# A change to a kernel

A Trainium2 kernel in raw Bass. Each change is traced through the code before it is run; then its result is given, and at the end why.

## The inputs

From the reference program:

~~~python
kernel_name = 'mk_gnn_resnorm_d2_gnn_r8_6b9563'
~~~

The reference program's inputs, by name, type and shape:

~~~text
x: float32 [6250, 96]
src: int32 [206250]
dst: int32 [206250]
edge_attr_4: float32 [206250, 4]
L0_gnn_W_node: float32 [96, 96]
L0_gnn_b_node: float32 [96]
L0_gnn_g_node: float32 [96]
L0_gnn_beta_node: float32 [96]
L0_gnn_W_edge: float32 [4, 96]
L0_gnn_b_edge: float32 [96]
L0_gnn_g_edge: float32 [96]
L0_gnn_beta_edge: float32 [96]
L0_gnn_W_msg: float32 [288, 96]
L0_gnn_b_msg: float32 [96]
L0_gnn_g_msg: float32 [96]
L0_gnn_beta_msg: float32 [96]
L1_gnn_W: float32 [3, 96, 96]
L1_gnn_att_src: float32 [3, 4, 24]
L1_gnn_att_dst: float32 [3, 4, 24]
L1_gnn_bias: float32 [3, 96]
~~~

## The kernel

This version passes the check below. Parts that the changes do not touch are left out, as marked.

~~~python
from contextlib import ExitStack
import concourse.bass as bass
from concourse import mybir
ALU = mybir.AluOpType
ACT = mybir.ActivationFunctionType
AX = mybir.AxisListType
F32 = mybir.dt.float32
I32 = mybir.dt.int32
BF16 = mybir.dt.bfloat16
P = 128
N, E, D, DE = 6250, 206250, 96, 4
LAYERS, H = 3, 4
C = D // H
EPS = 1e-5
SLOPE = 0.2
GAIN = 1 / SLOPE - 1
TPG = 7
GE = P * TPG
NG = -(-E // GE)
EPAD = NG * GE
NT = -(-N // P)
NPAD = NT * P
RING = 8
RING_M = 32
TOLD_M = 16
IDX_M = 4
CHUNK = 8
CHUNKS_A_GROUP = 13
NC = -(-NG // CHUNK)
IW = CHUNK * TPG
LAG = 4
LAG_M = 28
PACE_M = RING_M + RING_M // 8
WA = 32
NWA = NPAD // WA
SPARE_A = 2
TW = D + 1 + H
WX = TW + H
MW = D + 1
ROW_A = D + 4
TBW = WA + 4
PARTS = [(0, 0), (1, 0), (2, 0), (0, 1), (1, 1), (0, 2)]
KE = len(PARTS) * DE
KD = KE + 2
DIGIT = 7
QUADS_A = [[("row", -4), ("row", -3), ("row", -2), ("row", -1)],
           [("row", 0), ("row", 1), ("ready", 0), ("ready", 1)],
           [("table", 0), ("table", 1), ("slot", 0), ("slot", 1)],
           [("row", 0), ("row", 1), ("table", 0), ("table", 1)],
           [("table", -3), ("table", -2), None, None],
           [("slot", -3), ("slot", -2), None, None]]
QUADS_M = [[("ready", -1), ("ready", 0), ("ready", 1), ("slot_m", -1)],
           [("slot_m", 0), ("window", 0), ("window", 1), ("shift", 0)],
           [("shift", 1), ("node", -2), ("node", -1), None],
           [("edges", 2), ("edges", 3), ("node", 2), ("node", 3)],
           [("edges", 0), ("edges", 1), ("node", 0), ("node", 1)]]
LISTW = 64
AT_A, AT_M = 0, 4 * len(QUADS_A)
TOP = EPAD
BACK, STEPS_AT = 4, 8
PAIRS = NG * NWA // 2 + 2
LIST = -(-PAIRS // P) * P
CH = 512
FULL = E // CH
SPAN = 8
SURE = 4
KG = -(-NG // P)
MASKED = -1e30
# ... lines 69 to 75 stand in the diff
            return ctx.enter_context(nc.sbuf_tensor(name, shape, dt))
        def dram(name, shape, dt=F32):
            return nc.dram_tensor(name, shape, dt).ap()
        names = []
        def sem(name):
            names.append(name)
            return ctx.enter_context(nc.semaphore(name))
        table_m = dram("table_m", (NPAD, D))
        table_a = dram("table_a", (NPAD, TW))
        steps = dram("steps", (LIST, LISTW), I32)
        table_b = dram("table_b", (NPAD + WA, D))
        edge_parts = dram("edge_parts", (KD, EPAD), BF16)
        iota = sb("iota", [P, 2 * P])
        part = sb("part", [P, 1])
        part_i = sb("part_i", [P, 4], I32)
        ident = sb("ident", [P, P])
        ones = sb("ones", [P, P])
        dstf = sb("dstf", [P, (NG + 1) * TPG])
        ctl = sb("ctl", [1, 8], I32)
        ends = sb("ends", [1, NG], I32)
        select = sb("select", [P, WA, TBW])
        base_w = sb("base_w", [P, NWA + 1])
        pshift = sb("pshift", [P, WA])
        idx = sb("idx", [P, IDX_M, IW], I32)
        store = sb("store", [P, RING * TPG * TW + (NWA + SPARE_A) * ROW_A])
        rows = store[:, 0:RING * TPG * TW].rearrange("p (r j c) -> p r j c", r=RING, j=TPG)
        XT = sb("XT", [D + 1, NPAD + WA])
        xn = sb("xn", [P, NT, D])
        big = store[:, RING * TPG * TW:]
        w_all = sb("w_all", [D + 1, LAYERS, WX])
        bias_all = sb("bias_all", [D, LAYERS])
        w_l = sb("w_l", [D + 1, WX])
        bias_l = sb("bias_l", [D, 1])
        small = sb("small", [P, 64])
        rowsb = sb("rowsb", [P, 8, D])
        work = sb("work", [P, 8008])
        lnst = sb("lnst", [P, NT, 6])
        lnmv = sb("lnmv", [P, NT, 2])
        lnr = sb("lnr", [P, NT])
        ps = ctx.enter_context(nc.psum_tensor("ps", [P, 8, 512], F32))
        def bank(b, rows_, cols):
            return ps[0:rows_, b, 0:cols]
        s_e, s_dsti, s_we, s_cols, s_xw, s_late, s_ctl, s_xmem, s_xin = (
            sem(n) for n in ("s_e", "s_dsti", "s_we", "s_cols", "s_xw", "s_late", "s_ctl", "s_xmem", "s_xin"))
        s_iota = sem("s_iota")
        s_const = sem("s_const")
        s_v = sem("s_v")
        s_a = sem("s_a")
        s_p = sem("s_p")
        s_q = sem("s_q")
        wt = dict(
            Wn=sb("sWn", [D, D]), W1=sb("sW1", [D, D]), W2=sb("sW2", [D, D]), W3=sb("sW3", [D, D]),
 cols=sb("cols", [D, 8]),
            We6=sb("sWe6", [KE, D]), We_b=sb("sWe_b", [KE, D], BF16), We_dst=sb("sWe_dst", [KD, P], BF16),
            WT=sb("sWT", [D, LAYERS, D]), att=sb("att", [D, LAYERS, 2 * H]),
        )
        cols = wt["cols"]
        node_fix = sb("node_fix", [D + 1, D])
        sum_fix = sb("sum_fix", [D + 1, D])
        def split(dve, counted, v, parts):
            for k, p in enumerate(parts):
# ... lines 137 to 153 left out
        dst_c, dst_d = (store[:, 0:RING * TPG * TW][:, k * DSEG:(k + 1) * DSEG].bitcast(I32) for k in range(2))
# ... lines 155 to 158 left out
        lo_hi_i = sb("lohi", [P, 2 * KG], I32)
# ... lines 160 to 166 left out
        got_i = work[:, 6144 + LISTW:6144 + 2 * LISTW].bitcast(I32)
        FIELDS = ("q", "group", "base", "ready", "slot", "slot_m", "edges", "row", "table", "window", "shift", "node")
        of = {f: work[:, 5120 + 8 * k:5120 + 8 * k + STEPS_AT] for k, f in enumerate(FIELDS)}
        INTS = ("group", "ring", "ring_m", "base", "window", "table")
        int_of = {f: work[:, 5632 + 8 * k:5632 + 8 * k + STEPS_AT].bitcast(I32) for k, f in enumerate(INTS)}
# ... lines 172 to 179 left out
        lift = sb("lift", [D, P])
# ... lines 181 to 191 left out
        def load(eng, to, of, counted):
            eng.dma_start(to, of).then_inc(counted, 16)
        spare_w = work[0:KE, 1700:1700 + D]
        with nc.Block() as block:
            @block.sync
            def _(sp):
                dsti = work[:, 0:NG * TPG].bitcast(I32)
                load(sp, e_all, edge_view(edgeT), s_e)
                load(sp, dsti, dstg, s_dsti)
                load(sp, dst_c, dst.rearrange("(p n) -> p n", p=P), s_dst)
                with nc.allow_non_contiguous_dma(reason="columns of channels"):
                    for k in range(len(PARTS)):
                        load(sp, wt["We6"][k * DE:(k + 1) * DE, :], We, s_we)
                    for k, v in enumerate((bn, gn, betan, be, ge, betae, gm, betam)):
# ... lines 206 to 209 left out
                for e in range(3):
                    sp.wait_ge(s_split, 1 + 2 * e)
                    for k, (of_e, _) in enumerate(PARTS):
# ... lines 213 to 220 left out
                chunks = sp.value_load(ctl[0:1, 1:2], min_val=1, max_val=LIST // P)
                with sp.Fori(0, chunks) as c:
                    sp.wait_ge(s_rec, c + 1)
                    sp.dma_start(steps[bass.ds(c * P, P), :], got_i).then_inc(s_sent, 16)
# ... lines 225 to 228 left out
            def _(pool):
# ... lines 230 to 235 left out
            def _(act):
                load(act, XT[0:D, 0:NPAD], xT, s_xw)
                for k in range(2):
                    load(act, wt[f"W{k + 1}"][:], Wm[k * D:(k + 1) * D, :], s_xw)
                load(act, wt["Wn"][:], Wn, s_late)
                load(act, wt["W3"][:], Wm[2 * D:3 * D, :], s_late)
                with nc.allow_non_contiguous_dma(reason="columns of channels"):
# ... lines 243 to 265 left out
            def _(pe):
# ... lines 267 to 303 left out
                for b in range(NB):
# ... lines 305 to 307 left out
                    pe.matmul(bank(2 + b % 2, D, n), wt["Wn"][:], XT[0:D, b * 512:b * 512 + n],
                              start=True, stop=True).then_inc(s_n, 1)
            @block.vector
            def _(dve):
# ... lines 312 to 345 left out
                for k, (of_digit, by, op) in enumerate(zip(digits, (DIGIT, (1 << DIGIT) - 1), (ALU.arith_shift_right, ALU.bitwise_and))):
# ... lines 347 to 352 left out
                dve.tensor_copy(dstf[:, TPG:], work[:, 0:NG * TPG].bitcast(I32)).then_inc(s_const, 1)
# ... lines 354 to 402 left out
                dve.sem_inc(s_ctl, 1)
                link(dve.tensor_scalar(small[:, 26:27], part[:], 2.0, float(-BACK), ALU.mult, ALU.add))
                link(dve.tensor_scalar(of["q"], iota[:, 0:STEPS_AT], small[:, 26:27], None, ALU.add))
                link(dve.memset(got, 0.0))
                dve.wait_ge(s_we, 16 * len(PARTS))
                we = wt["We6"][:]
                for v in (1, 2):
                    lead = DE * min(k for k, (_, w) in enumerate(PARTS) if w == v)
                    link(dve.tensor_copy(wt["We_b"][:], we))
                    link(dve.tensor_scalar(small[0:KE, 2 + v:3 + v], part[0:KE, :], float(lead), None, ALU.is_ge))
                    link(dve.tensor_scalar(spare_w, wt["We_b"][:], small[0:KE, 2 + v:3 + v], None, ALU.mult))
                    link(dve.tensor_tensor(we, we, spare_w, ALU.subtract))
                dve.tensor_copy(wt["We_dst"][0:KE, 0:D], we)
                def over_groups(v):
                    return v.unsqueeze(2).broadcast_to([P, STEPS_AT, NG])
                def over_steps(v):
                    return v.unsqueeze(1).broadcast_to([P, STEPS_AT, NG])
                chunks = dve.value_load(ctl[0:1, 1:2], min_val=1, max_val=LIST // P)
                with dve.Fori(0, chunks) as c:
                    n = 0
                    def link(ins):
                        nonlocal n
                        n += 1
                        ins.then_inc(s_l, 1)
                        dve.wait_ge(s_l, OPS * c + n)
                    OPS = 15
                    link(dve.tensor_tensor(hit, over_steps(endv[:, 0, :]), over_groups(of["q"]), ALU.is_le))
                    link(dve.tensor_reduce(of["group"], hit, AX.X, ALU.add))
                    link(dve.tensor_tensor(hit, over_steps(iota[:, 0:NG]), over_groups(of["group"]), ALU.is_equal))
                    link(dve.tensor_tensor(hit, hit, over_steps(endv[:, 1, :]), ALU.mult))
                    link(dve.tensor_reduce(of["base"], hit, AX.X, ALU.add))
                    link(dve.scalar_tensor_tensor(of["base"], of["q"], float(WA), of["base"], ALU.mult, ALU.add))
                    dve.tensor_scalar(of["group"], of["group"], float(NG - 1), None, ALU.min)
                    link(dve.tensor_scalar(of["base"], of["base"], float(NPAD), 0.0, ALU.min, ALU.max))
                    dve.tensor_copy(int_of["group"], of["group"])
                    link(dve.tensor_copy(int_of["base"], of["base"]))
                    dve.tensor_scalar(int_of["ring"], int_of["group"], RING - 1, None, ALU.bitwise_and)
                    dve.tensor_scalar(int_of["ring_m"], int_of["group"], RING_M - 1, None, ALU.bitwise_and)
                    dve.tensor_scalar(int_of["window"], int_of["base"], 5, None, ALU.arith_shift_right)
                    link(dve.tensor_scalar(int_of["table"], int_of["base"], WA - 1, None, ALU.bitwise_and))
                    for f, of_int in (("window", "window"), ("table", "table"), ("shift", "table")):
                        dve.tensor_copy(of[f], int_of[of_int])
                    dve.tensor_copy(of["node"], of["base"])
                    dve.tensor_copy(of["slot_m"], int_of["ring_m"])
                    link(dve.tensor_copy(of["slot"], int_of["ring"]))
                    dve.tensor_scalar(of["edges"], of["group"], float(GE), None, ALU.mult)
                    dve.tensor_scalar(of["ready"], of["group"], 1.0, float(TPG), ALU.add, ALU.mult)
                    dve.tensor_scalar(of["row"], of["window"], float(ROW_A), None, ALU.mult)
                    link(dve.tensor_scalar(of["slot_m"], of["slot_m"], float(TPG * D), None, ALU.mult))
                    dve.tensor_scalar(of["slot"], of["slot"], float(TPG * TW), None, ALU.mult)
                    link(dve.tensor_scalar(of["table"], of["table"], float(TBW), None, ALU.mult))
                    for k, entry in enumerate(e for quad in (*QUADS_A, *QUADS_M) for e in quad):
                        if entry:
                            f, d = entry
                            last = dve.tensor_copy(got[:, k:k + 1], of[f][:, d + BACK:d + BACK + 1])
                    link(last)
                    link(dve.tensor_copy(got_i, got))
                    dve.sem_inc(s_rec, 1)
                    link(dve.tensor_scalar(of["q"], of["q"], float(2 * P), None, ALU.add))
                    assert n == OPS
                    dve.wait_ge(s_sent, 16 * c + 16)
                dve.wait_ge(s_w, 1)
                got_w = ps[0:D, 4, 256:256 + LAYERS * 2 * H].rearrange("p (l k h) -> p l k h", l=LAYERS, k=2)
# ... lines 466 to 472 stand in the diff
            eng.wait_ge(counted, register)
        sp_wanted, dve_wanted, pe_wanted = (e.alloc_register(f"wanted{k}") for k, e in enumerate((nc.sync, nc.vector, nc.tensor)))
        most = PAIRS - 2
        bounds = dict(row=(0, NWA * ROW_A), ready=(TPG, NG * TPG), window=(0, NWA), table=(0, (WA - 1) * TBW),
                      slot=(0, (RING - 1) * TPG * TW), slot_m=(0, (RING_M - 1) * TPG * D), edges=(0, EPAD - GE),
                      node=(0, NPAD), shift=(0, WA - 1))
        def listed(eng, quads, at_quads, wanted, i):
            k0, k1 = wanted[0], wanted[-1] + 1
            _, values = nc.values_load_multi_w_load_instructions(
                steps[bass.ds(i, 1), at_quads + 4 * k0:at_quads + 4 * k1], engines=[eng.engine], min_val=0, max_val=TOP,
                skip_runtime_bounds_check_because="the list is made of steps within these bounds")
            return {e: nc.s_assert_within(v, *bounds[e[0]], skip_runtime_bounds_check_because=
                                          "the list is made of steps within these bounds")
                    for e, v in zip(sum(quads[k0:k1], []), values) if e}
        def take_pairs(eng, quads, at_quads, wanted, step, last_apart=False):
            pairs = SURE + eng.value_load(ctl[0:1, 0:1], min_val=NG // 2 - SURE, max_val=most - SURE)
            def told_of(i):
                return listed(eng, quads, at_quads, wanted, i) if wanted else {}
            def pair(i, told, live):
                for par in (0, 1):
                    step(2 * i + par, par, lambda lag: live(par, lag), lambda f, lag: told[f, par - lag])
            ends_told = [told_of(pairs + k) for k in range(-1 if last_apart else 0, 2)]
            pair(0, told_of(0), lambda par, lag: lag <= par)
            pair(1, told_of(1), lambda par, lag: lag <= 2 + par)
            with eng.Fori(2, pairs - 1 if last_apart else pairs) as i:
                pair(i, told_of(i), lambda par, lag: True)
            if last_apart:
                pair(pairs - 1, ends_told[0], lambda par, lag: lag >= 0)
            pair(pairs, ends_told[-2], lambda par, lag: lag > par)
            pair(pairs + 1, ends_told[-1], lambda par, lag: lag > 2 + par)
        def release(sp, g):
            _, (end,) = nc.values_load_multi_w_load_instructions(
                ends[0:1, bass.ds(g, 1)], engines=[sp.engine], min_val=1, max_val=NG * (NWA + 1),
                skip_runtime_bounds_check_because="every group has one step or more, and no more than the windows")
            wait_positive(sp, shared["done"], end, sp_wanted)
            sp.sem_inc(shared["freed"], 1)
        def edge_block(quads, at_quads, table, width, emit, passes):
# ... lines 510 to 541 stand in the diff
                            release(sp, g - LAG)
                @block.gpsimd
                def _(pool):
                    def gather(g, k, c):
                        if k % CHUNK == 0:
                            pool.wait_ge(s_idx[k // CHUNK], c * 16 + 16)
                        if not (isinstance(g, int) and g < RING):
                            pool.wait_ge(freed, g - (RING - 1))
# ... lines 550 to 556 stand in the diff
                    for g in range(2 * CHUNK):
                        gather(g, g, 0)
                        if g == 1:
                            for v in emit.cleared_within:
                                pool.sem_clear(v)
                    with pool.Fori(1, NG // (2 * CHUNK)) as i:
                        for k in range(2 * CHUNK):
                            gather(i * (2 * CHUNK) + k, k, i)
                    for g in range(NG // (2 * CHUNK) * 2 * CHUNK, NG):
                        gather(g, g % (2 * CHUNK), g // (2 * CHUNK))
                @block.vector
                def _(dve):
                    take_pairs(dve, quads, at_quads, emit.vector_quads, emit.vector(dve))
                @block.scalar
                def _(act):
                    act.preload_act_table(ACT.Exp)
                    take_pairs(act, quads, at_quads, emit.scalar_quads, emit.scalar(act))
                @block.tensor
                def _(pe):
                    take_pairs(pe, quads, at_quads, emit.tensor_quads, emit.tensor(pe))
        TAIL = E - FULL * CH
        MACRO = FULL // SPAN
        REST = FULL - MACRO * SPAN
        e_in = work[0:KE, 0:SPAN * CH].bitcast(BF16).rearrange("p (b n) -> p b n", b=2)
        relu_u = work[0:D, 4704:4704 + 4 * CH].rearrange("p (b n) -> p b n", b=4)
        RING_END = RING_M * TPG * D
        estat = store[0:D, RING_END:RING_END + (FULL + 1) * 6].rearrange("p (n s) -> p n s", s=6)
        eq = work[:, 0:2 * TPG * WA].rearrange("p (s j n) -> p s j n", s=2, j=TPG)
        uT = work[:, 448:448 + 2 * GE].rearrange("p (s e) -> p s e", s=2)
        squares = work[:, 2240:2240 + TPG * D].rearrange("p (j c) -> p j c", j=TPG)
        square_sums = work[:, 2912:2912 + D]
        group_squares = work[:, 2912 + D:2912 + 2 * D]
        weights = work[:, 4096:4096 + 2 * D].rearrange("p (s c) -> p s c", s=2)
        bias_b = work[D:, 4288:4288 + D]
        vsum = work[:, 4704:4704 + TPG * D].rearrange("p (j c) -> p j c", j=TPG)
        rr = work[:, 5376:5376 + 2 * TPG * MW].rearrange("p (s j c) -> p s j c", s=2, j=TPG)
        edges_in = work[0:KD, 6752:6752 + GE].bitcast(BF16).rearrange("p (s e) -> p s e", s=2)
        b_in = work[D:, 7648:7648 + 2 * D].rearrange("p (s c) -> p s c", s=2)
        inside = small[:, 44:44 + 2 * TPG].rearrange("p (s j) -> p s j", s=2)
        selects = select[:].rearrange("p b k -> p (b k)")
        HALVES = [(0, 4), (4, TPG)]
        def rows_of(slot):
            return rows.rearrange("p r j c -> p (r j c)")[:, bass.ds(slot, TPG * TW)].rearrange("p (j c) -> p j c", c=TW)
        def message_rows(slot):
            return store[:, bass.ds(slot, TPG * D)].rearrange("p (j c) -> p j c", c=D)
        s_ein = [sem(f"s_ein{b}") for b in range(2)]
        s_u = sem("s_u")
        s_ru = sem("s_ru")
        s_st = sem("s_st")
        s_ew = sem("s_ew")
        s_sq = sem("s_sq")
        s_nodes = sem("s_nodes")
        s_nfix = sem("s_nfix")
        s_node = sem("s_node")
        s_node_added = sem("s_node_added")
        s_clear = sem("s_clear")
        s_weights_m = sem("s_weights_m")
        s_midx = [sem(f"s_midx{k}") for k in range(IDX_M)]
        s_edges = [sem(f"s_edges{k}") for k in range(2)]
        s_bin = [sem(f"s_bin{k}") for k in range(2)]
        m_sems = {n: sem(n) for n in (
            "eq_ready", "win_ready", "eqt_ready", "u_ready", "ut_ready", "pre_ready", "v_ready",
            "rr_ready", "s_ready", "inside_ready", "squares_ready", "squares_reduced", "squares_added")}
        NODE_BANKS = [4, 5, 6, 0, 1, 2, 3]
        lift_n = sb("lift_n", [D, D + 1])
        def node_bank(b):
            return NODE_BANKS[b % len(NODE_BANKS)]
        with nc.Block() as block:
            @block.sync
            def _(sp):
                def load_chunks(i, b):
                    if not (isinstance(i, int) and i == 0):
                        sp.wait_ge(s_u, 2 * SPAN * i - SPAN + SPAN * b)
                    sp.dma_start(e_in[:, b, :],
                                 edge_parts[0:KE, bass.ds(i * (2 * SPAN * CH) + b * SPAN * CH, SPAN * CH)]).then_inc(s_ein[b], 16)
                def load_indices(c, b):
                    sp.dma_start(idx[:, b, :], src[:, bass.ds(c * IW, IW)]).then_inc(s_midx[b], 16)
# ... lines 634 to 643 left out
                sp.dma_start(xn[0:N - (NT - 1) * P, NT - 1, :], x[(NT - 1) * P:N, :]).then_inc(s_xin, 16)
# ... lines 645 to 650 left out
                def hand_over(k, half_turns):
                    sp.wait_ge(shared[f"gat{k}"], half_turns * (16 * TPG) + 16 * TPG)
                    sp.sem_inc(shared["landed"], TPG)
                for g in range(LAG_M):
                    hand_over(g % TOLD_M, g // TOLD_M)
                    if g % CHUNK == CHUNK - 1:
                        load_indices(g // CHUNK + IDX_M, g // CHUNK)
                LOOPS = (NG - LAG_M - RING_M) // RING_M
                with sp.Fori(0, LOOPS) as i:
                    for u in range(RING_M):
                        k = LAG_M + u
                        hand_over(k % TOLD_M, i * (RING_M // TOLD_M) + k // TOLD_M)
                        if k % CHUNK == CHUNK - 1:
                            load_indices(i * IDX_M + k // CHUNK + IDX_M, k // CHUNK % IDX_M)
                        release(sp, i * RING_M + u)
                for g in range(LAG_M + LOOPS * RING_M, NG):
                    hand_over(g % TOLD_M, g // TOLD_M)
                    if g % CHUNK == CHUNK - 1 and g // CHUNK + IDX_M < NC:
                        load_indices(g // CHUNK + IDX_M, g // CHUNK % IDX_M)
# ... lines 670 to 672 left out
            def _(pool):
                def gather(g, k, turn):
                    if k % CHUNK == 0:
                        pool.wait_ge(s_midx[k // CHUNK], turn * 16 + 16)
                    if not (isinstance(turn, int) and turn == 0 and k < TOLD_M):
                        pool.wait_ge(shared[f"gat{k % TOLD_M}"], (turn * (RING_M // TOLD_M) + k // TOLD_M) * (16 * TPG))
                        pool.sem_inc(shared["paced"], 1)
                    for j in range(TPG):
                        at = k % CHUNK * TPG + j
                        pool.indirect_dma_start(store[:, (k * TPG + j) * D:(k * TPG + j + 1) * D], None, table_m,
                                                bass.IndirectOffsetOnAxis(ap=idx[:, k // CHUNK, at:at + 1], axis=0)).then_inc(shared[f"gat{k % TOLD_M}"], 16)
# ... lines 684 to 692 left out
                def gather_later(i, k):
                    pool.wait_ge(shared["freed"], i * RING_M + (k - (RING_M - 1)))
# ... lines 695 to 702 left out
            def _(pe):
# ... lines 704 to 745 left out
                def edge_product(q, par):
                    pe.wait_ge(s_edges[par], q * 8 + (16 - 8 * par))
                    if not (isinstance(q, int) and q < 2):
# ... lines 749 to 754 left out
                def message_product(k, par):
# ... lines 756 to 758 left out
                    if not (isinstance(k, int) and k == 0):
# ... lines 760 to 766 left out
                def node_sums(k, par):
                    pe.wait_ge(s["rr_ready"], k + 1)
                    if not (isinstance(k, int) and k < 2):
                        pe.wait_ge(shared["done"], k - 1)
# ... lines 771 to 782 left out
            def _(act):
# ... lines 784 to 807 left out
                def load_edges(par, column):
                    act.dma_start(edges_in[:, par, :], edge_parts[:, bass.ds(column, GE)]).then_inc(s_edges[par], 16)
                def load_b(par, node):
                    act.dma_start(b_in[:, par, :], table_b[bass.ds(node, WA), :]).then_inc(s_bin[par], 16)
                act.wait_ge(s_tab_b, 16 * 2)
                first = listed(act, QUADS_M, AT_M, (4,), 0)
                for par in range(2):
                    load_edges(par, first["edges", par])
                    load_b(par, first["node", par])
                def edge_relu(q, par):
                    act.wait_ge(s["u_ready"], q + 1)
                    if not (isinstance(q, int) and q < 2):
# ... lines 820 to 822 left out
                def message(k, par):
                    act.wait_ge(s["v_ready"], k + 1)
                    if not (isinstance(k, int) and k < 2):
                        act.wait_ge(s["s_ready"], k - 1)
                    nc.scalar.activation(rr[:, par, :, 0:D], vsum, ACT.Relu).then_inc(s["rr_ready"], 1)
                def square(k, par):
                    act.wait_ge(s["rr_ready"], k + 1)
                    act.wait_ge(s["inside_ready"], k + 1)
                    if not (isinstance(k, int) and k == 0):
# ... lines 832 to 835 left out
                def step(q, par, live, at):
                    if live(0):
                        edge_relu(q, par)
                    if live(-2):
                        load_edges(par, at("edges", -2))
# ... lines 841 to 848 left out
            def _(dve):
                s = m_sems
                dve.memset(xn[:, NT - 1, :], 0.0).then_inc(s_xmem, 1)
                for b in range(NB):
                    m = min(512, N - b * 512)
# ... lines 854 to 870 left out
                with dve.Fori(0, FULL // 4) as i:
                    for j in range(4):
                        dve.wait_ge(s_ru, 4 * i + j + 1)
                        dve.bn_stats(estat[:, bass.ds(4 * i + j, 1), :].rearrange("p n s -> p (n s)"), relu_u[:, j, :]).then_inc(s_st, 1)
# ... lines 875 to 904 left out
                def accumulate(k, par, at):
                    dve.wait_ge(s["s_ready"], k + 1)
                    if isinstance(k, int) and k == 0:
                        dve.wait_ge(s_clear, 1)
                    else:
                        dve.wait_ge(shared["done"], k)
                    sums = acc_m[:, bass.ds(at("node", 2), WA)]
                    dve.tensor_tensor(sums, sums, ps[0:MW, 6 + par, 0:WA], ALU.add).then_inc(shared["done"], 1)
                def add_squares(k, par):
                    dve.wait_ge(s["squares_ready"], k + 1)
                    if not (isinstance(k, int) and k == 0):
# ... lines 916 to 919 left out
                def match_turned(q, par, at):
                    dve.wait_ge(s["u_ready"], q + 1)
                    if not (isinstance(q, int) and q < 2):
                        dve.wait_ge(s["pre_ready"], 2 * q - 2)
                    dve.tensor_scalar(uT[D:, par].rearrange("p (b n) -> p b n", b=2), ps[D:, 2 * par:2 * par + 2, 0:GE // 2],
                                      base_w[D:, bass.ds(at("window", 0), 1)], pshift[D:, bass.ds(at("shift", 0), 1)],
# ... lines 926 to 928 left out
                def match(q, par, at):
                    d = dstf[:, bass.ds(at("ready", 0), TPG)]
                    dve.scalar_tensor_tensor(eq[:, par], d.unsqueeze(2).broadcast_to([P, TPG, WA]), base_w[:, bass.ds(at("window", 0), 1)],
                                             iota[:, bass.ds(at("shift", 0), WA)].unsqueeze(1).broadcast_to([P, TPG, WA]),
# ... lines 933 to 935 left out
                def add_source(k, par, at):
                    wait_positive(dve, shared["landed"], at("ready", 1), dve_wanted)
                    if not (isinstance(k, int) and k == 0):
# ... lines 939 to 967 left out
        folded = store[:, 0:RING * TPG * TW][:, 0:NT * D].rearrange("p (t c) -> p t c", c=D)
        rden = sb("rden", [P, NWA])
# ... lines 970 to 982 left out
        def pair_of(row, column):
            return big[:, bass.ds(row, 2 * ROW_A)].rearrange("p (k c) -> p k c", k=2)[:, :, column]
        class Attention:
            sems = shared
# ... lines 987 to 996 left out
            def vector(dve):
                s = a_sems
                def accumulate(k, par, at):
                    dve.wait_ge(s["parted"], k + 1)
                    for v in range(2):
                        a = big[:, bass.ds(at("row", 4) + v * ROW_A, D + 1)]
                        last = dve.scalar_tensor_tensor(a, a, keep[:, par, v:v + 1], part_sums[:, par, v, :], ALU.mult, ALU.add)
                    last.then_inc(shared["done"], 1)
                def maximum(k, par, at):
                    dve.wait_ge(s["positive_ready"], k + 1)
                    dve.sem_inc(s["turned"], 1)
# ... lines 1008 to 1011 left out
                def mismatch(q, par, at):
                    wait_positive(dve, shared["landed"], at("ready", 0), dve_wanted)
                    if isinstance(q, int) and q == 1:
                        dve.wait_ge(s["a_ready"], 1)
                    d = dstf[:, bass.ds(at("ready", 0), TPG)].unsqueeze(2).broadcast_to([P, TPG, WA])
                    dve.scalar_tensor_tensor(ne, d, big[:, bass.ds(at("row", 0) + BASE, 1)],
                                             selects[:, bass.ds(at("table", 0), WA)].unsqueeze(1).broadcast_to([P, TPG, WA]),
                                             ALU.subtract, ALU.not_equal).then_inc(s["ne_ready"], 1)
                def mask(q, par, at):
# ... lines 1021 to 1023 left out
                    source = rows_of(at("slot", 0))[:, :, D + 1:D + 1 + H].unsqueeze(3).broadcast_to([P, TPG, H, WA])
                    dve.tensor_tensor(masked[:, par], pen.unsqueeze(2).broadcast_to([P, TPG, H, WA]), source, ALU.add).then_inc(s["a_ready"], 1)
# ... lines 1026 to 1038 left out
                def step(q, par, live, at):
# ... lines 1040 to 1044 left out
                    if live(4):
                        if not live(0):
                            dve.wait_ge(shared["done"], q - 4)
# ... lines 1048 to 1052 left out
            def scalar(act):
# ... lines 1054 to 1059 left out
                def copy_probs(k, par, at):
                    act.wait_ge(s["pt_ready"], k + 1)
                    if not (isinstance(k, int) and k < 2):
# ... lines 1063 to 1065 left out
                def exponentials(k, par, at):
                    act.wait_ge(s["shift_ready"], k + 1)
                    if not (isinstance(k, int) and k < 2):
                        act.wait_ge(shared["done"], k - 1)
# ... lines 1070 to 1072 left out
                def parts(k, par, at):
                    act.wait_ge(s["o_ready"], k + 1)
                    for v in range(2):
                        last = nc.scalar.activation(part_sums[:, par, v, :], ps[:, 6 + par, 0:D + 1], ACT.Copy,
                                                    scale=selects[:, bass.ds(at("table", 3) + WA + v, 1)])
                    last.then_inc(s["parted"], 1)
                def prepare(q, par, at):
                    if not (isinstance(q, int) and q < 2):
                        act.wait_ge(s["positive_ready"], q - 1)
                    nc.scalar.activation(both[:, par, 0:1], big[:, bass.ds(at("row", 0) + ROW_A + LOGIT, 1)], ACT.Copy,
                                         scale=selects[:, bass.ds(at("table", 0) + WA + 1, 1)]).then_inc(s["both_ready"], 1)
                    nc.scalar.activation(cur[:, par], selects[:, bass.ds(at("table", 0) + WA, 4)], ACT.Copy)
                    act.wait_ge(s["both_ready"], q + 1)
                    nc.scalar.activation(alone[:, par:par + 1], big[:, bass.ds(at("row", 0) + LOGIT, 1)], ACT.Identity,
                                         bias=both[:, par, 0:1],
                                         scale=selects[:, bass.ds(at("table", 0) + WA, 1)]).then_inc(s["alone_ready"], 1)
# ... lines 1089 to 1101 left out
            def tensor(pe):
                s = a_sems
                def turn_probs(k, par, at):
                    pe.wait_ge(s["p_ready"], k + 1)
                    if not (isinstance(k, int) and k == 0):
# ... lines 1107 to 1110 left out
                def turn_mask(q, par, at):
                    pe.wait_ge(s["a_ready"], q + 1)
                    if not (isinstance(q, int) and q < 2):
# ... lines 1114 to 1118 left out
                def weighted_sums(k, par, at):
                    pe.wait_ge(s["pts_ready"], k + 1)
                    if not (isinstance(k, int) and k < 2):
                        pe.wait_ge(shared["done"], k - 1)
# ... lines 1123 to 1152 left out
        def logits(dve, t0, t1):
            for h in range(H):
                for q in range(QUARTERS):
                    last = dve.tensor_scalar(acc[h * WA:(h + 1) * WA, QUARTERS * t0 + q:QUARTERS * t1:QUARTERS, LOGIT],
                                             stage[q * WA:(q + 1) * WA, t0:t1, TW + h], GAIN, None, ALU.mult)
# ... lines 1158 to 1188 left out
        lnshift = sb("lnshift", [P, NT])
        with nc.Block() as block:
            @block.tensor
            def _(pe):
# ... lines 1193 to 1204 left out
                def turn(b):
# ... lines 1206 to 1212 left out
                for b in range(NB + 4):
                    if b < NB:
                        add_up(b)
                    if 3 <= b < NB + 3:
                        turn(b - 3)
# ... lines 1218 to 1224 left out
            def _(act):
# ... lines 1226 to 1248 left out
            def _(dve):
# ... lines 1250 to 1256 left out
                link(dve.tensor_reduce(total, acc_m[0:D, 0:N], AX.X, ALU.add))
# ... lines 1258 to 1307 left out
            def _(pool):
# ... lines 1309 to 1321 left out
            def _(sp):
                for c in range(NCH):
                    t0, t1 = span(c)
                    sp.wait_ge(s_first, chunks[c][-1] + 1)
                    sp.dma_start(table_rows[:, t0:t1, :], stage[:, t0:t1, 0:TW]).then_inc(s_first_table, 16)
                sp.wait_ge(s_first_table, 16 * NCH)
        b_sems = {n: sem(n) for n in ("s_weights", "s_rden", "s_fold", "s_fold_pool", "s_turn", "s_x", "s_product", "s_stage", "s_table")}
        Attention.cleared_within = tuple(b_sems.values())
        with nc.Fori(0, LAYERS - 1) as l:
            edge_block(QUADS_A, AT_A, table_a, TW, Attention, l)
            with nc.Block() as block:
                @block.gpsimd
                def _(pool):
# ... lines 1335 to 1337 left out
                    for v in (*cleared, *a_sems.values()):
                        pool.sem_clear(v)
                @block.scalar
                def _(act):
                    nc.scalar.activation(bias_l[:], bias_all[:, bass.ds(l, 1)], ACT.Copy)
                    nc.scalar.activation(w_l[:], w_all[:, bass.ds(l + 1, 1), :].rearrange("p l c -> p (l c)"),
# ... lines 1344 to 1360 left out
                def _(dve):
# ... lines 1362 to 1369 left out
                def _(pe):
                    def turn(b):
# ... lines 1372 to 1380 left out
                    for b in range(NB + 1):
                        if b < NB:
                            turn(b)
# ... lines 1384 to 1389 left out
                def _(sp):
                    for c in range(NCH):
                        t0, t1 = span(c)
                        sp.wait_ge(b_sems["s_stage"], chunks[c][-1] + 1)
                        sp.dma_start(table_rows[:, t0:t1, :], stage[:, t0:t1, 0:TW]).then_inc(b_sems["s_table"], 16)
                    sp.wait_ge(b_sems["s_table"], 16 * NCH)
        edge_block(QUADS_A, AT_A, table_a, TW, Attention, LAYERS - 1)
# ... lines 1397 to 1408 left out
        with nc.Block() as block:
            @block.tensor
            def _(pe):
                pe.matmul(ps[:, 0, 0:D], ones[0:1, :], rowsb[0:1, 1, :], start=True, stop=True).then_inc(s_row, 1)
            @block.gpsimd
            def _(pool):
# ... lines 1415 to 1420 left out
                    pool.wait_ge(s_biased, 2 * c + 1)
                    pool.tensor_scalar(v, v, 0.0, None, ALU.max).then_inc(s_biased, 1)
                    pool.wait_ge(s_biased, 2 * c + 2)
                    pool.tensor_tensor(xn[:, t0:t1, :], xn[:, t0:t1, :], v, ALU.add).then_inc(s_res, 1)
            @block.scalar
            def _(act):
                nc.scalar.activation(rowsb[:, 7, 0:1], ones[:, 0:1], ACT.Sqrt)
                for c in range(NCH):
                    t0, t1 = span(c)
                    act.wait_ge(s_var5, c + 1)
                    nc.scalar.activation(lnr[:, t0:t1], lnr[:, t0:t1], ACT.Sqrt).then_inc(s_root5, 1)
                    act.wait_ge(s_scaled5, c + 1)
                    for t in range(t0, t1):
                        last = nc.scalar.activation(xn[:, t, :], xn[:, t, :], ACT.Identity, bias=lnshift[:, t:t + 1], scale=lnr[:, t:t + 1])
                    last.then_inc(s_fin, 1)
            @block.vector
            def _(dve):
                n = 0
                def link(ins):
                    nonlocal n
                    n += 1
                    ins.then_inc(s_d5, 1)
                    dve.wait_ge(s_d5, n)
                def measure(c):
                    t0, t1 = span(c)
                    dve.wait_ge(s_res, c + 1)
                    for t in range(t0, t1):
                        last = dve.bn_stats(lnst[:, t, :], xn[:, t, :])
                    link(last)
                    for t in range(t0, t1):
                        last = dve.bn_aggr(lnmv[:, t, :], lnst[:, t, :])
                    link(last)
                    dve.tensor_scalar(lnr[:, t0:t1], lnmv[:, t0:t1, 1], EPS, None, ALU.add).then_inc(s_var5, 1)
                def scale(c):
                    t0, t1 = span(c)
                    dve.wait_ge(s_root5, c + 1)
                    link(dve.reciprocal(lnr[:, t0:t1], lnr[:, t0:t1]))
                    dve.scalar_tensor_tensor(lnshift[:, t0:t1], lnmv[:, t0:t1, 0], -1.0, lnr[:, t0:t1], ALU.mult, ALU.mult).then_inc(s_scaled5, 1)
                dve.wait_ge(s_row, 1)
                dve.tensor_copy(rowsb[:, 6, :], ps[:, 0, 0:D]).then_inc(s_row, 1)
                divisors(dve, s_den)
                for c in range(NCH + 2):
                    if c < NCH:
                        fold(dve, c, range(QUARTERS)).then_inc(s_last, 1)
                    if c >= 2:
                        scale(c - 2)
                    if 1 <= c < NCH + 1:
                        measure(c - 1)
            @block.sync
            def _(sp):
                for c in range(NCH):
                    t0, t1 = span(c)
                    whole = min(t1, NT - 1)
                    sp.wait_ge(s_fin, c + 1)
                    if whole > t0:
                        sp.dma_start(out[t0 * P:whole * P, :].rearrange("(t p) c -> p t c", p=P), xn[:, t0:whole, :]).then_inc(s_out, 16)
                    if t1 == NT:
                        sp.dma_start(out[(NT - 1) * P:N, :], xn[0:N - (NT - 1) * P, NT - 1, :]).then_inc(s_out, 16)
                sp.wait_ge(s_out, 16 * OUTS)
_RENAME = dict(
    Wn="L0_gnn_W_node", bn="L0_gnn_b_node", gn="L0_gnn_g_node", betan="L0_gnn_beta_node",
# ... lines 1482 to 1488 stand in the diff
    import concourse.bacc as _bacc
    from concourse import mybir as _mybir
    from concourse.bass_utils import run_bass_kernel_spmd as _run
    given = {k: _np.ascontiguousarray(inputs[v]) for k, v in _RENAME.items()}
    x = _np.ascontiguousarray(inputs["x"])
    given["x"] = x
    given["xT"] = _np.concatenate([x.T, _np.zeros((D, NPAD - N), x.dtype)], axis=1)
# ... lines 1496 to 1501 stand in the diff
    given["edgeT"] = _np.concatenate([attr.T, _np.zeros((DE, EPAD - E), attr.dtype)], axis=1)
    given["WlT"] = _np.ascontiguousarray(_np.transpose(given["Wl"], (0, 2, 1)))
    nc = _bacc.Bacc("TRN2", target_bir_lowering=False, num_devices=1)
    arrays, args = {}, []
    for name in _ORDER:
        a = _np.ascontiguousarray(given[name])
        arrays[f"in_{name}_dram"] = a
        args.append(nc.dram_tensor(f"in_{name}_dram", a.shape, _mybir.dt.from_np(a.dtype), kind="ExternalInput").ap())
    args.append(nc.dram_tensor("out_0_dram", (N, D), _mybir.dt.float32, kind="ExternalOutput").ap())
    gnn_kernel(nc, *args)
    r = _run(nc, [arrays], core_ids=[0])
    return r.results[0]["out_0_dram"]
~~~

## The check

Each version is built for the chip and then run in the instruction-level simulator with its race detector on. The run must end, and the outputs must be finite and agree with the reference within bounds. A version can fail by a data race, a semaphore race, a deadlock, NaN or inf, wrong values, a read of memory that it has not written, or a refusal by the build. The simulator fills memory that was never written with NaN and refuses most reads of bytes that still belong to an earlier tile. The race detector takes semaphore waits and drains, with what follows from them, as order. Queue order serves between TensorE's matmuls and transposes, except in the row-tile case below; on another engine it does not order a compute instruction's write after an earlier compute instruction's read, whatever the distance. It also counts as data races, when nothing orders them, two engines on one PSUM bank and 32-partition quadrant, reads included; two matmuls from different row tiles of one tiling mode into one bank and quadrant; and two Pool instructions in which different Q7 cores both read or both write the same 16 partitions, the cores being counted from each operand's start partition. A wait on an engine's compute instruction covers its earlier compute instructions. Most reads of SBUF or PSUM bytes last written under another tensor's name are refused, padding included.

## Change 1, to the kernel above

~~~diff
--- before.py
+++ after.py
@@ -69,7 +69,7 @@
 FLOOR = 1e20
 PENALTY = 3e30
 PADDED = 1e9
-def gnn_kernel(nc, x, xT, src, dst, dstg, edgeT, Wn, bn, gn, betan, We, be, ge, betae,
+def gnn_kernel(nc, x, xT, src, src_row, dst, dstg, edgeT, Wn, bn, gn, betan, We, be, ge, betae,
                Wm, bm, gm, betam, Wl, WlT, att_src, att_dst, bias, out):
     with ExitStack() as ctx:
         def sb(name, shape, dt=F32):
@@ -466,7 +466,9 @@
                 dve.tensor_copy(w_all[0:D, :, D + 1:TW], got_w[:, :, 0, :])
                 dve.tensor_copy(w_all[0:D, :, TW:WX], got_w[:, :, 1, :])
         shared = {f"gat{k}": sem(f"gat{k}") for k in range(TOLD_M)}
-        shared |= {n: sem(n) for n in ("idx0", "idx1", "landed", "paced", "done", "freed")}
+        shared |= {n: sem(n) for n in ("idx0", "idx1", "landed", "paced", "done", "freed", "row_list", "row_landed", "tile_placed", "list_seen", "rows_seen")}
+        sp_list = sb("sp_list", [1, P], I32)
+        sp_tile = sb("sp_tile", [P, TW])
         cleared = [v for n, v in shared.items() if not n.startswith("gat")]
         def wait_positive(eng, counted, value, register):
             eng.reg_alu(register, value, 0, ALU.max)
@@ -510,32 +512,59 @@
             s_idx = [emit.sems[f"idx{k}"] for k in range(2)]
             s_gat = [emit.sems[f"gat{k}"] for k in range(RING)]
             landed, paced, done, freed = (emit.sems[n] for n in ("landed", "paced", "done", "freed"))
+            SPAN_G = 2 * CHUNK
+            SP_GROUP = (SPAN_G - 1 + RING) % SPAN_G
             with nc.Block() as block:
                 @block.sync
                 def _(sp):
                     def load_indices(c, b):
                         sp.dma_start(idx[:, b, :], src[:, bass.ds(c * IW, IW)]).then_inc(s_idx[b], 16)
-                    def hand_over(k, turn):
-                        sp.wait_ge(s_gat[k], before[len(range(k, NG, RING))] + turn * (16 * TPG) + 16 * TPG)
+                    def hand_over(k, turn, spans=0):
+                        a_span = 2 * TPG - (k == SP_GROUP % RING)
+                        sp.wait_ge(s_gat[k], before[gathered[k]] + spans * (16 * a_span) + turn * (16 * TPG) + 16 * TPG)
                         sp.sem_inc(landed, TPG)
-                    gathered = {len(range(k, NG, RING)): len(range(k, NG, TOLD_M)) for k in range(RING)}
-                    before = {n: sp.snap(passes * (16 * TPG * n) + 16 * TPG * m) if not isinstance(passes, int)
-                              else 16 * TPG * (passes * n + m) for n, m in gathered.items()}
+                    LOOPS = (NG - LAG - RING) // SPAN_G
+                    gathered = {k: (TPG * len(range(k, NG, RING)) - LOOPS * (k == SP_GROUP % RING), TPG * len(range(k, NG, TOLD_M)))
+                                for k in range(RING)}
+                    before = {(n, m): sp.snap(passes * (16 * n) + 16 * m) if not isinstance(passes, int)
+                              else 16 * (passes * n + m) for n, m in set(gathered.values())}
                     for c in range(2):
                         load_indices(c, c)
                     for g in range(LAG):
                         hand_over(g, 0)
-                    SPAN_G = 2 * CHUNK
-                    LOOPS = (NG - LAG - RING) // SPAN_G
+                    def load_row_list(g):
+                        sp.dma_start(sp_list[:], src_row[bass.ds(g, 1), :]).then_inc(emit.sems["row_list"], 16)
+                    def load_rows(r0, r1):
+                        _, listed_rows = nc.values_load_multi_w_load_instructions(
+                            sp_list[0:1, r0:r1], engines=[sp.engine], min_val=0, max_val=N - 1,
+                            skip_runtime_bounds_check_because="the sources of edges are nodes")
+                        for p, v in zip(range(r0, r1), listed_rows):
+                            sp.dma_start(sp_tile[p:p + 1, 0:width], table[bass.ds(v, 1), :]).then_inc(emit.sems["row_landed"], 16)
+                    def place_tile(i):
+                        sp.wait_ge(emit.sems["row_landed"], i * (16 * P) + 16 * P)
+                        sp.sem_inc(emit.sems["rows_seen"], 1)
+                        sp.dma_start(rows[:, SP_GROUP % RING, TPG - 1, 0:width], sp_tile[:, 0:width]).then_inc(emit.sems["tile_placed"], 16)
+                        sp.wait_ge(emit.sems["tile_placed"], i * 16 + 16)
+                        sp.sem_inc(emit.sems["rows_seen"], 1)
+                    load_row_list(SPAN_G + SP_GROUP)
                     with sp.Fori(0, LOOPS) as i:
                         for u in range(SPAN_G):
                             k = LAG + u
-                            hand_over(k % RING, 2 * i + k // RING)
+                            hand_over(k % RING, k // RING, i)
                             if k % CHUNK == CHUNK - 1:
                                 load_indices(2 * i + k // CHUNK + 2, k // CHUNK % 2)
                             release(sp, i * SPAN_G + u)
+                            if u == 0:
+                                sp.wait_ge(emit.sems["row_list"], i * 16 + 16)
+                                sp.sem_inc(emit.sems["list_seen"], 1)
+                            if u < SPAN_G - 1:
+                                load_rows(P * u // (SPAN_G - 1), P * (u + 1) // (SPAN_G - 1))
+                            else:
+                                load_row_list(i * SPAN_G + 2 * SPAN_G + SP_GROUP)
+                                place_tile(i)
+                    sp.wait_ge(emit.sems["row_list"], 16 * (LOOPS + 1))
                     for g in range(LAG + LOOPS * SPAN_G, NG):
-                        hand_over(g % RING, g // RING)
+                        hand_over(g % RING, g // RING - 2 * LOOPS, LOOPS)
                         if g % CHUNK == CHUNK - 1 and g // CHUNK + 2 < NC:
                             load_indices(g // CHUNK + 2, g // CHUNK % 2)
                         if g - LAG + RING < NG:
@@ -550,7 +579,7 @@
                         if not (isinstance(g, int) and g < emit.paced_from):
                             pool.wait_ge(emit.steps_told, g - emit.lead)
                             pool.sem_inc(paced, 1)
-                        for j in range(TPG):
+                        for j in range(TPG - (k == SP_GROUP and not isinstance(g, int))):
                             at = k % CHUNK * TPG + j
                             pool.indirect_dma_start(rows[:, k % RING, j, 0:width], None, table,
                                                     bass.IndirectOffsetOnAxis(ap=idx[:, k // CHUNK, at:at + 1], axis=0)).then_inc(s_gat[k % RING], 16)
@@ -1482,7 +1511,7 @@
     We="L0_gnn_W_edge", be="L0_gnn_b_edge", ge="L0_gnn_g_edge", betae="L0_gnn_beta_edge",
     Wm="L0_gnn_W_msg", bm="L0_gnn_b_msg", gm="L0_gnn_g_msg", betam="L0_gnn_beta_msg",
     Wl="L1_gnn_W", att_src="L1_gnn_att_src", att_dst="L1_gnn_att_dst", bias="L1_gnn_bias")
-_ORDER = ["x", "xT", "src", "dst", "dstg", "edgeT", "Wn", "bn", "gn", "betan", "We", "be", "ge", "betae",
+_ORDER = ["x", "xT", "src", "src_row", "dst", "dstg", "edgeT", "Wn", "bn", "gn", "betan", "We", "be", "ge", "betae",
           "Wm", "bm", "gm", "betam", "Wl", "WlT", "att_src", "att_dst", "bias"]
 def kernel(**inputs):
     import numpy as _np
@@ -1496,6 +1525,7 @@
     source, target = _np.asarray(inputs["src"]), _np.asarray(inputs["dst"])
     source = _np.concatenate([source, _np.zeros(NC * CHUNK * GE - E, source.dtype)])
     given["src"] = source.reshape(NC * CHUNK, P, TPG).transpose(1, 0, 2).reshape(P, NC * IW)
+    given["src_row"] = source.reshape(NC * CHUNK, P, TPG)[:, :, TPG - 1]
     given["dst"] = _np.concatenate([target, _np.full(EPAD - E, NPAD - 1, target.dtype)])
     given["dstg"] = given["dst"].reshape(NG, P, TPG).transpose(1, 0, 2).reshape(P, NG * TPG)
     attr = _np.asarray(inputs["edge_attr_4"])
~~~

### Trace

1. Diff, hunk by hunk.
 - Signature: a new DRAM input `src_row`.
 - Shared semaphores: `row_list`, `row_landed`, `tile_placed`, `list_seen`, `rows_seen`. New SBUF: `sp_list` [1,128] int32, `sp_tile` [128,101] fp32.
 - Sync block of `edge_block`: `SP_GROUP`, new `hand_over` counts, new `gathered`/`before` keys, row loads, tile placement into `rows[:, 7, 6, :]`, tail counts.
 - Pool `gather`: one indirect DMA fewer for `k == SP_GROUP` inside the `Fori`.
 - Host: `_ORDER` and `given["src_row"]`.

2. Constants. GE = 896, NG = 231, NC = 29, SPAN_G = 16, SP_GROUP = (15+8)%16 = 7, ring slot 7. LOOPS = (231-4-8)//16 = 13. The Pool loop is `pool.Fori(1, NG // (2 * CHUNK))`, i = 1..13, so the short groups are 23, 39, ..., 215: thirteen of them. Groups 0..15 and 224..230 have integer g and keep seven gathers. Sync trips i = 0..12 place tiles for groups 16i+23 = 23..215, so the two sets agree.

3. Host data. `source` has 232·896 entries. `src` puts edge g·896 + p·7 + j at partition p, column g·7+j. `src_row[g, p]` takes j = 6 of the same reshape, which is the source the skipped gather would have used. Shape is (232, 128); the contiguous copy is made in the `_ORDER` loop. The argument order matches the signature. The dtype is that of `src`, which already fills the int32 `idx`.

4. Does the list index run out? First load: row 16+7 = 23. Trip i loads `i * SPAN_G + 2 * SPAN_G + SP_GROUP` = 16i+39: 39 on trip 0, 231 on trip 12. Row 231 is the last of 232. The final, unused list is inside the tensor.

5. Counts on `gat7`. Formula: before + spans·16·13 + turn·112 + 112. Trip 0: group 7 wants 112, group 15 wants 224. Trip 1: group 23 wants 208+112 = 320; real gathers 7+7+6 = 20, times 16 = 320. Group 31 wants 432 = 27·16. Trip 2, group 39: 416+112 = 528 = 33·16. Tail: group 215 has turn 26-26 = 0 and spans 13, giving 2704+112 = 2816; real count is 26·7-12+6 = 176, times 16 = 2816. Group 223: 2928 = 183·16. All match.

6. Other slots have a_span 14. Trip i, k = 16, slot 0: 224i + 224 + 112 = 112(2i+3), and group 16i+16 is the (2i+3)th of its slot. Tail g = 212, slot 4: 13·224+112 = 3024 = 27·112. Correct.

7. Across layers the `gat` semaphores are not cleared. `gathered[7]` = (7·28-13, 7·14) = (183, 98): 183 is exactly what one pass posts, and 98 is the message phase's fourteen groups. Slots 0..6 give (203, 105). The `before` keys are the same tuples, so the lookup succeeds.

8. Coverage of `sp_tile`. For u = 0..14 the ranges are 128u//15 to 128(u+1)//15: 0–8, 8–17, ..., 119–128. All 128 rows are written, each with `width` = TW = 101 columns. `place_tile` waits i·2048+2048 = 128·16 per trip; the next trip's row loads come after `place_tile`, so no later increment can fill that count. The highest value is 13·2048 = 26624, in one pass.

9. `tile_placed` posts 16 per trip and is waited to i·16+16 before trip i+1 writes `sp_tile`. That orders the tile's read before the next writes, and the landed tile before the announcement.

10. Is ring slot 7 free when the tile is written? At u = 15 the order is hand over 16i+19, `release(sp, i * SPAN_G + u)` for group 16i+15, then `place_tile(i)`. The preceding tenant of slot 7 is group 16i+23-8 = 16i+15. `release` waits `done` to that group's end, so its readers are past. The gather for 16i+15, j = 6, had been handed over at u = 11. Pool's six gathers for 16i+23 write other columns j = 0..5.

11. Is the tile announced too early? Group 16i+23 is handed over on trip i+1 at u = 3, or in the tail at g = 215 for i = 12. Both follow the `tile_placed` wait on the same sequencer, and `sem_inc(landed, TPG)` follows. Vector's `mismatch` waits on `landed`, and the remaining readers follow from it.

12. Deadlock? `row_list` is posted before the loop and at each u = 15; the wait at u = 0 is i·16+16 with i+1 loads issued. Final wait 16·14 matches fourteen loads. `place_tile` needs only DMAs already issued. The `freed` of the same u is raised before these waits; later ones stand behind them and Pool may wait for those, but these waits need only DMAs already issued, so they end. `paced` still counts one per group.

13. `sp_list` is overwritten at u = 15 by `load_row_list`, ahead of the `row_landed` wait in `place_tile`. The last reads are the register loads of u = 14. Can the DMA overtake them? No semaphore is waited for this: the u = 15 `release` waits on group 16i+15, not on sync's u = 14 loads. What remains is that these are sequencer register loads, and the row DMAs of u = 14 take their addresses from those registers. They are issued by the same sequencer before the list DMA, so the values are already in registers. The Trainium skill's page on advanced engine details describes control instructions as executed by the sequencer in its loop, unlike engine instructions pushed to a queue. That favours order, but does not state how the detector counts such a read, so some risk stays open.

14. The list write against the reads: the wait on `row_list` at u = 0 precedes every load. Across layers the final `row_list` wait drains the last list DMA, and the new names are in `cleared` because they do not begin with "gat"; Pool clears that list in the next block, so the counts start at zero each layer.

15. Legality. The row copies are plain same-dtype SP DMAs, which the Trainium skill's DMA page assigns to the HWDGE; offsets are by register on the DRAM side only. Descriptors per DMA are few. `sp_tile` to `store` is an SBUF copy with partitions in dim 0. `table_a` was stored and waited for in an earlier block.

16. Space. Growth is 512 + 404 = 916 bytes per partition. The printed tensors, with these, come to about 207.8 thousand bytes against about 212,800 usable; allocations in left-out lines cannot be added, so the total is not closed, but the margin printed is about 5,000 bytes.

17. Weighing. Counts, slots, indices and clears all agree. The riskiest new access is the list DMA over `sp_list` after the register loads of u = 14; it rests on the sequencer having finished those loads before the row DMAs that use them. The slot-7 write is closed by `release(sp, i * SPAN_G + u)`. The forecast is a pass, with a reported data race on `sp_list` the chief alternative.

Verdict before the run: it passes the check (chance of passing: 66 in 100).

### Result

The version passed the check. It also gave the right result on a Trainium2 chip.

## Why change 1 passed

A near version failed with a semaphore race:

~~~text
SemaphoreRace: Pool (I-9791) clears semaphore 157:row_list from 224 to 0 but is not ordered after these increments of it, which may then land after it:
  SP (I-7024) (incremented it to 224)
~~~

From that version to this one:

~~~diff
--- before.py
+++ after.py
@@ -520,7 +520,7 @@
                     def load_indices(c, b):
                         sp.dma_start(idx[:, b, :], src[:, bass.ds(c * IW, IW)]).then_inc(s_idx[b], 16)
-                    def hand_over(k, turn, placed=0):
-                        placed = placed * 16 if k == SP_GROUP % RING else 0
-                        sp.wait_ge(s_gat[k], before[gathered[k]] + turn * (16 * TPG) + 16 * TPG - placed)
+                    def hand_over(k, turn, spans=0):
+                        a_span = 2 * TPG - (k == SP_GROUP % RING)
+                        sp.wait_ge(s_gat[k], before[gathered[k]] + spans * (16 * a_span) + turn * (16 * TPG) + 16 * TPG)
                         sp.sem_inc(landed, TPG)
                     LOOPS = (NG - LAG - RING) // SPAN_G
@@ -551,5 +551,5 @@
                         for u in range(SPAN_G):
                             k = LAG + u
-                            hand_over(k % RING, 2 * i + k // RING, i)
+                            hand_over(k % RING, k // RING, i)
                             if k % CHUNK == CHUNK - 1:
                                 load_indices(2 * i + k // CHUNK + 2, k // CHUNK % 2)
@@ -563,6 +563,7 @@
                                 load_row_list(i * SPAN_G + 2 * SPAN_G + SP_GROUP)
                                 place_tile(i)
+                    sp.wait_ge(emit.sems["row_list"], 16 * (LOOPS + 1))
                     for g in range(LAG + LOOPS * SPAN_G, NG):
-                        hand_over(g % RING, g // RING, LOOPS)
+                        hand_over(g % RING, g // RING - 2 * LOOPS, LOOPS)
                         if g % CHUNK == CHUNK - 1 and g // CHUNK + 2 < NC:
                             load_indices(g // CHUNK + 2, g // CHUNK % 2)
~~~

The place most easily broken is the clear of `row_list` between layers. `load_row_list` runs once before the loop and once at u = 15 of each of 13 trips: 14 DMAs, 14·16 = 224. The wait at u = 0, `i * 16 + 16`, reaches only 208 on trip 12, so no wait inside the loop covers the last list, row 231, which is never used. `row_list` is in `cleared`, and Pool runs `pool.sem_clear(v)` in the next block.

The added `sp.wait_ge(emit.sems["row_list"], 16 * (LOOPS + 1))` waits for 224, so SP cannot leave its block before that increment has landed.

The near version lacks this line. Its message names the pair: Pool clears `row_list` "from 224 to 0", unordered after SP's increment to 224. The rule, that an increment must be ordered before the clear, comes from the message. The Trainium skill's DMA page says that only the full increment shows completion, so issuing the DMA does not order its increment before the clear.

The other new DMA semaphores are drained: `row_landed` to 26624 and `tile_placed` to 208 by `place_tile`.

The rewritten `hand_over` gives the old numbers: 224i − 16i = 208i on slot 7, 224i elsewhere.

The trace in hindsight. Step 14 decided it: "the final `row_list` wait drains the last list DMA" before Pool's clear, with the count 16·14 from step 12. Recounted: LOOPS 13, 2816 and 2928 on `gat7`, 183 per pass and 98 for the message phase, row 231, and about 207,844 printed bytes.

The result settles step 13's doubt for the detector: no race is reported on `sp_list`; the chip run was also right. Step 13 leaned on inference about register loads. Step 11's remaining readers and step 15's store of `table_a`, printed only as `table_rows`, rested on left-out lines. Step 17 ranked `sp_list` as riskiest; the near version's failure was the clear that step 14 had closed.

To carry over. When a prefetch DMA issued a trip ahead increments a semaphore that another engine later clears, count its issues against the waits and check that the last, unused one is waited for before the clear.
